# A change to a kernel

A Trainium2 kernel in raw Bass. Each change is traced through the code before it is run; then its result is given, and at the end why.

## The inputs

From the reference program:

~~~python
kernel_name = 'mk_adaln_d2_jaxref_r8_f7e1dc'
~~~

The reference program's inputs, by name, type and shape:

~~~text
L0_attn_hidden_states: float32 [2, 1024, 256]
L0_attn_in_proj_w: float32 [1024, 256]
L0_attn_conv_w: float32 [512, 4]
L0_attn_conv_b: float32 [512]
L0_attn_x_proj_w: float32 [48, 512]
L0_attn_dt_proj_w: float32 [512, 16]
L0_attn_dt_proj_b: float32 [512]
L0_attn_A_log: float32 [512, 16]
L0_attn_D: float32 [512]
L0_attn_out_proj_w: float32 [256, 512]
L0_ffn_router_w: float32 [8, 256]
L0_ffn_gate_w: float32 [8, 688, 256]
L0_ffn_up_w: float32 [8, 688, 256]
L0_ffn_down_w: float32 [8, 256, 688]
L0_c: float32 [2, 256]
L0_wmod: float32 [256, 1536]
L1_attn_Wq: float32 [3, 256, 256]
L1_attn_Wk: float32 [3, 256, 256]
L1_attn_Wv: float32 [3, 256, 256]
L1_attn_fc_w: float32 [256, 256]
L1_attn_fc_b: float32 [256]
L1_ffn_norm1_w: float32 [256]
L1_ffn_norm2_w: float32 [256]
L1_ffn_wq: float32 [256, 2048]
L1_ffn_wk: float32 [256, 512]
L1_ffn_wv: float32 [256, 512]
L1_ffn_wo: float32 [2048, 256]
L1_ffn_gate_w: float32 [256, 8]
L1_ffn_w1: float32 [8, 256, 512]
L1_ffn_w3: float32 [8, 256, 512]
L1_ffn_w2: float32 [8, 512, 256]
L1_c: float32 [2, 256]
L1_wmod: float32 [256, 1536]
~~~

## The kernel

This version passes the check below. Parts that the changes do not touch are left out, as marked.

~~~python
from contextlib import ExitStack, contextmanager
import numpy as np
import concourse.bass as bass
from concourse import mybir
P = 128
F32 = mybir.dt.float32
BF16 = mybir.dt.bfloat16
F32R = mybir.dt.float32r
I32 = mybir.dt.int32
U32 = mybir.dt.uint32
ALU = mybir.AluOpType
ACT = mybir.ActivationFunctionType
AX_X = mybir.AxisListType.X
B, L, D = 2, 1024, 256
NT = B * L // P
TB = L // P
KC = D // P
EPS = 1e-5
DI, NS, DTR, DC = 512, 16, 16, 4
CD = DI // P
# ... lines 21 to 25 left out
SA, CA, GA, SB, CB, GB = range(6)
class Own:
    def __init__(self, eng, sem):
        self.eng, self.sem, self.base, self.n = eng, sem, 0, 0
    def mark(self, ins):
        ins.then_inc(self.sem, 1)
        self.n += 1
    def wait(self):
        self.eng.wait_ge(self.sem, self.base + self.n)
# ... lines 35 to 49 left out
def flat(ap):
    return ap.rearrange("p a b -> p (a b)")
def dve_rstd(dve, own, src, nrm, g, turn, rms, landed=None):
    st, mean, var, sd, rstd, t = nrm
# ... lines 54 to 75 left out
    st, mean, var, sd, rstd, t = nrm
# ... lines 77 to 81 left out
def over(ap, n):
    p, d = ap.shape
    return ap.rearrange("p (a d) -> p a d", a=1).to_broadcast([p, n, d])
def modvec(mod, b, which):
    return mod[:, ds(b), ds(which * D, D)].rearrange("p a d -> p (a d)")
def modulation(nc, g, c_in, wmod, c_next, wmod_next, hidden, ident_in):
    ctx = ExitStack()
    with ctx:
        sb = lambda n, s, d=F32: ctx.enter_context(nc.sbuf_tensor(f"m_{n}", s, d))
        def sem(n):
            s = ctx.enter_context(nc.semaphore(f"m_{n}"))
            g.spent.append(s)
            return s
# ... lines 95 to 98 left out
        s_mm, s_raw, s_own, s_row, s_rowed, s_fit, s_kept = (sem(n) for n in ("mm", "raw", "own", "row", "rowed", "fit", "kept"))
        mod, ps = g.mod, g.ps
# ... lines 101 to 168 left out
def mamba(nc, g, w_in, conv_w, conv_b, xproj, dtw, dtb, a_log, dskip, w_out):
    ctx = ExitStack()
    with ctx:
        sb = lambda n, s, d=F32: ctx.enter_context(nc.sbuf_tensor(f"mb_{n}", s, d))
        x, mod, ps, ident, nrm = g.x, g.mod, g.ps, g.ident, g.nrm
        def sem(n):
            s = ctx.enter_context(nc.semaphore(f"mb_{n}"))
            g.spent.append(s)
            return s
        st, mean, var, sd, rstd, t_unused = nrm
        BK = B * CD
        NIT = BK * NS
        bb, dg = sb("bb", [P, NS, L]), sb("dg", [P, NS, L])
        ud = sb("ud", [P, 2, 2, L])
# ... lines 183 to 212 stand in the diff
        s_cout = sem("cout")
        s_zero, s_zfill, s_dgout, s_relu = sem("zero"), sem("zfill"), sem("dgout"), sem("relu")
        s_ud, s_xz, s_gout = [sem("ud0"), sem("ud1")], sem("xz"), sem("gout")
        s_bb, s_dgin = [sem(f"bb{q}") for q in range(NS // 2)], [sem(f"dgin{q}") for q in range(NS // 2)]
        s_da, s_dbx, s_h, s_tp, s_ht, s_y = sem("da"), sem("dbx"), sem("h"), sem("tp"), sem("ht"), sem("y")
        s_skip, s_gated, s_gin, s_op, s_res = sem("skip"), sem("gated"), sem("gin"), sem("op"), sem("res")
# ... lines 219 to 226 stand in the diff
            loads = [(cw[:, :, :], conv_w.rearrange("(k p) n -> p k n", p=P)), (cb[:, :], conv_b), (db[:, :], dtb),
                     (dsk[:, :], dskip), (am[:, :, :], a_log.rearrange("(k p) n -> p k n", p=P)),
                     (wx, xproj.rearrange("(k p) n -> p k n", p=P)), (wdt, dtw)]
            for dst, src in loads:
# ... lines 231 to 280 stand in the diff
                if kk > 0:
                    sp.wait_ge(s_gated, kk)
                    sp.dma_start(d_g[kk - 1], xz[:, 0, :]).then_inc(s_gout, 16)
                    sp.wait_ge(s_gout, 16 * kk)
                sp.dma_start(xz[:, 0, :], d_xa[kk]).then_inc(s_xz, 16)
                sp.dma_start(xz[:, 1, :], d_z[kk]).then_inc(s_xz, 16)
            def load_rows(b, q):
                if b > 0:
                    sp.wait_ge(s_dbx, (b * CD - 1) * NS + 2 * q + 2)
                with nc.allow_non_contiguous_dma(reason="one row for all partitions"):
# ... lines 291 to 324 stand in the diff
                        load_diag(1, q - 1)
                    load_ud(kk + 1)
                    load_diag(1, NS // 2 - 1)
                elif kk + 1 < BK:
# ... lines 329 to 335 left out
                    sp.dma_start(gt[b][k], d_g[b * CD + k]).then_inc(s_gin, 16)
            sp.wait_ge(s_gin, 16 * BK)
# ... lines 338 to 400 stand in the diff
                for half in range(2):
                    cut = slice(half * 512, (half + 1) * 512)
                    dve.scalar_tensor_tensor(xz[:, 0, cut], xz[:, 0, cut], dsk[:, kk % CD:kk % CD + 1], ps[:, 6 + half, :],
                                             ALU.mult, ALU.add).then_inc(s_skip, 1)
            for at in range(NIT):
# ... lines 406 to 411 stand in the diff
                if n == 1 and kk > 0:
                    skip(kk - 1)
            skip(BK - 1)
            dve.wait_ge(s_skip, 2 * BK)
            dve.tensor_tensor(xz[:, 0, :], xz[:, 0, :], xz[:, 1, :], ALU.mult).then_inc(s_gated, 1)
            dve.wait_ge(s_tp, 2 * NIT)
            for j in range(NT):
                dve.wait_ge(s_op, j + 1)
                if j >= 2:
                    dve.wait_ge(s_res, j - 1)
                own(dve.tensor_tensor(tmp[:, j % 2, :], ps[:, j % 8, 0:D], mod[:, j // TB, GA * D:(GA + 1) * D], ALU.mult))
                dve.tensor_tensor(x[:, j, :], x[:, j, :], tmp[:, j % 2, :], ALU.add).then_inc(s_res, 1)
        @block.scalar
        def _(act):
            act.wait_ge(s_in, 16 * 7)
# ... lines 427 to 512 stand in the diff
            decay(0)
            decay(1)
            for at in range(NIT):
                for half in range(2):
                    act.wait_ge(s_tp, 2 * at + half + 1)
                    if at >= 2:
                        act.wait_ge(s_y, at - 1)
                    act.activation(hts[:, at % 2, half * 512:(half + 1) * 512], ps[:, 4 + half, :], ACT.Copy).then_inc(s_ht, 1)
                if at + 2 < NIT:
                    decay(at + 2)
# ... lines 523 to 538 stand in the diff
                    pool.wait_ge(s_h, at - 1)
                pool.tensor_tensor(dbx[:, at % 2, :], ud[:, kk % 2, 0, :], bb[:, n, :], ALU.mult).then_inc(s_dbx, 1)
                if n == 3 and kk > 0:
                    pool.wait_ge(s_skip, 2 * kk)
# ... lines 543 to 615 stand in the diff
                    if at >= 1:
                        pe.wait_ge(s_ht, 2 * (at - 1) + half + 1)
                    for q in range(4):
                        c = (4 * half + q) * P
                        tr = pe.transpose(ps[:, 4 + half, q * P:(q + 1) * P], h[:, at % 2, c:c + P], ident[:, :])
# ... lines 621 to 630 stand in the diff
                        pe.wait_ge(s_skip, 2 * kk - 1 + half)
                    for q in range(4):
                        c = (4 * half + q) * P
                        mm = pe.matmul(ps[:, 6 + half, q * P:(q + 1) * P], hts[:, at % 2, c:c + P], dg[:, n, c:c + P],
                                       start=(n == 0 and q == 0), stop=(n == NS - 1), skip_group_check=True)
                mm.then_inc(s_y, 1)
# ... lines 637 to 651 left out
class Carve:
    def __init__(self, ap):
        self.ap, self.at = ap, 0
    def __call__(self, shape, dtype=F32):
# ... lines 656 to 658 left out
        words = n // 2 if dtype == BF16 else n
# ... lines 660 to 667 left out
def spread(ap, n):
    p, d = ap.shape
    return ap.rearrange("p (d a) -> p d a", a=1).to_broadcast([p, d, n])
# ... lines 671 to 675 left out
def moe(nc, g, layer, F, router, gate_w, up_w, down_w, hs=None, norm_w=None, out=None, ahead=()):
    ctx = ExitStack()
    with ctx:
        sb = lambda n, s, d=F32: ctx.enter_context(nc.sbuf_tensor(f"e{layer}_{n}", s, d))
        sem = lambda n: g.moe_sems[n]
        x, mod, ps, ident = g.x, g.mod, g.ps, g.ident
# ... lines 682 to 684 left out
        NF = len(FCH)
        FULL = F // P
        HALF = NF // 2
        S = SLOT_TILES
        W = D + EXP
        RING = 4
        NG = NT // 4
# ... lines 692 to 694 left out
        xn = g.raw[:, 0:NT * W].rearrange("p (a b) -> p a b", a=NT)
# ... lines 696 to 706 left out
        xT, hT = c([2, KC * P]), c([2, NF * P])
# ... lines 708 to 715 left out
        cmpt, idv, id1, pad = c([S, EXP - 1]), c([2, S]), c([S]), c([S])
# ... lines 717 to 732 left out
        modT = sb("modT", [P, 4 * KC]) if hs is None else None
        nwb = sb("nwb", [P, D]) if norm_w is not None else None
        res = scr.rearrange("p (a b) -> p a b", a=NT)
        rows = nc.dram_tensor(f"e{layer}_rows", [ROWS + P, W], F32, kind="Internal").ap()
        acc = nc.dram_tensor(f"e{layer}_acc", [ROWS + P, D], F32, kind="Internal").ap()
        s_in, s_acc, s_rows, s_pad = sem("in"), sem("acc"), sem("rows"), sem("pad")
        s_w = [sem(f"w{e}") for e in range(EXP)]
        s_own, s_nrm, s_xn, s_wt = sem("own"), sem("nrm"), sem("xn"), sem("wt")
        s_cols, s_modT, s_res = sem("cols"), sem("modT"), sem("res")
        s_tr, s_xT, s_lg, s_lgT, s_bt = sem("tr"), sem("xT"), sem("lg"), sem("lgT"), sem("bt")
# ... lines 743 to 746 left out
        s_thp, s_hts, s_y, s_ys, s_end = sem("thp"), sem("hts"), sem("y"), sem("ys"), sem("end")
# ... lines 748 to 751 left out
        def _(sp):
# ... lines 753 to 772 left out
            with nc.allow_non_contiguous_dma(reason="8 weights of a token"):
                sp.dma_start(rows[0:ROWS, D:W].rearrange("(j p) d -> p j d", p=P), xn[:, :, D:W]).then_inc(s_rows, 16)
            sp.dma_start(rows[ROWS:ROWS + P, :], xn[:, 0, :]).then_inc(s_rows, 16)
            for e in range(2, EXP):
                if e == 3:
# ... lines 778 to 784 stand in the diff
                sp.dma_start(dst, src).then_inc(landed, 16)
            sp.wait_ge(s_add, 16 * S)
            if out is not None:
                sp.dma_start(out, acc[0:ROWS, :]).then_inc(s_end, 16)
# ... lines 789 to 801 stand in the diff
                pool.indirect_dma_start(xin[:, i % RING, :], None, rows[:, :],
# ... lines 803 to 817 left out
        def _(act):
# ... lines 819 to 822 left out
            for r in range(NG):
# ... lines 824 to 828 left out
                for k in range(KC):
                    if hs is None:
                        q = (r // (NG // B)) * 2 * KC + k
                        ins = act.activation(xTg[:, r % 2, k, :], ps[:, 2 * (r % 2) + k, :], ACT.Identity,
# ... lines 833 to 966 left out
        def _(dve):
            own = Own(dve, s_own)
            st, mean, var, sd, rstd, t = nrm
            if hs is None:
                dve_rstd(dve, own, x, nrm, g, 1, False)
                for j in range(NT):
                    ins = dve.tensor_scalar(xn[:, j, 0:D], x[:, j, :], mean[:, j:j + 1], rstd[:, j:j + 1], ALU.subtract, ALU.mult)
# ... lines 974 to 979 left out
            else:
# ... lines 981 to 983 left out
                for j in range(NT):
                    if j == TB:
                        norm.inverse(1, 1)
                    ins = dve.scalar_tensor_tensor(xn[:, j, 0:D], hs[:, j, :], rstd[:, j:j + 1], nwb[:, :], ALU.mult, ALU.mult)
# ... lines 988 to 994 left out
            if hs is None:
                for b in range(B):
                    h = xn[:, b * TB:(b + 1) * TB, 0:D]
                    dve.wait_ge(s_tr, (b + 1) * NG // B)
# ... lines 999 to 1004 stand in the diff
            own(dve.tensor_copy(lg, ps[:, 6, 0:P].rearrange("p (j e) -> p e j", e=EXP)))
# ... lines 1006 to 1038 left out
            own.wait()
            own(dve.tensor_scalar(tilef[:, :], slotf[:, :], 1.0 / P, 0.5 / P - 0.5, ALU.mult, ALU.add))
            own(dve.tensor_scalar(tilef[:, :], tilef[:, :], 12582912.0, -12582912.0, ALU.add, ALU.add))
            own.mark(dve.scalar_tensor_tensor(inf[:, :], tilef[:, :], -float(P), slotf[:, :], ALU.mult, ALU.add))
# ... lines 1043 to 1049 stand in the diff
            for k in range(2):
                own.mark(dve.tensor_tensor(v[:, 1, k * NT:(k + 1) * NT, :], oht[:, k * NT:(k + 1) * NT, :], spread(jcol, S), ALU.mult))
            own.wait()
# ... lines 1053 to 1110 left out
        self.dve, self.own, self.g, self.hs = dve, own, g, hs
# ... lines 1112 to 1114 left out
    def spread(self, b, rms):
        dve, own = self.dve, self.own
        st, mean, var, sd, rstd, t = self.g.nrm
        c = slice(b * TB, (b + 1) * TB)
        own.wait()
        own(dve.tensor_tensor(mean[:, c], st[:, c, 1], st[:, c, 4], ALU.add))
        own(dve.tensor_tensor(t[:, c], st[:, c, 1], st[:, c, 4], ALU.subtract))
        own(dve.scalar_tensor_tensor(t[:, c], t[:, c], 0.25, t[:, c], ALU.mult, ALU.mult))
        own(dve.tensor_tensor(var[:, c], st[:, c, 2], st[:, c, 5], ALU.add))
        own(dve.scalar_tensor_tensor(var[:, c], var[:, c], 1.0 / D, t[:, c], ALU.mult, ALU.add))
        own(dve.tensor_scalar(mean[:, c], mean[:, c], 0.5, None, ALU.mult))
        if rms:
            own(dve.tensor_tensor(t[:, c], mean[:, c], mean[:, c], ALU.mult))
            own(dve.tensor_tensor(var[:, c], var[:, c], t[:, c], ALU.add))
        dve.tensor_scalar(var[:, c], var[:, c], EPS, None, ALU.add).then_inc(self.g.s_var, 1)
    def inverse(self, b, turn):
        dve, own = self.dve, self.own
        st, mean, var, sd, rstd, t = self.g.nrm
# ... lines 1133 to 1140 left out
        mean, rstd = self.g.nrm[1], self.g.nrm[4]
# ... lines 1142 to 1146 left out
        ins = self.dve.tensor_tensor(h, h, over(self.g.mod[:, j0 // TB, which * D:(which + 1) * D], n), op)
        self.own(ins)
    def scaled(self, dst, j0, n, nwb):
        rstd = self.g.nrm[4]
# ... lines 1151 to 1161 left out
class Ahead:
    AHEAD = 4
    def __init__(self, ctx, nc, g, hs):
        sb = lambda n, s, d=F32: ctx.enter_context(nc.sbuf_tensor(f"h_{n}", s, d))
        sem = lambda n: ctx.enter_context(nc.semaphore(f"h_{n}"))
        self.hs = hs
        self.hT, self.wh = ([sb(n + half, shape, F32R) for half in ("hi", "lo")] for n, shape in (("hT", [P, KC, L]), ("wh", [P, KC, WC])))
# ... lines 1169 to 1173 left out
        at, part = 0, {}
# ... lines 1175 to 1201 left out
        sb = lambda n, s, d=F32: ctx.enter_context(nc.sbuf_tensor(f"a1_{n}", s, d))
        sem = lambda n: ctx.enter_context(nc.semaphore(f"a1_{n}"))
        x, mod, ps, ident, hs = g.x, g.mod, g.ps, g.ident, pre.hs
# ... lines 1205 to 1210 left out
        late_hT = [sb("hT" + half, [P, KC, L], F32R) for half in ("hi", "lo")]
# ... lines 1212 to 1222 left out
        s_fc, s_own, s_xn, s_fold, s_gafb = sem("fc"), sem("own"), sem("xn"), sem("fold"), sem("gafb")
# ... lines 1224 to 1276 left out
        def pair(n):
            return flat(ps[:, 2 * (n % 2):2 * (n % 2) + 2, :])
# ... lines 1279 to 1386 left out
            def product(n):
                act.wait_ge(s_prod, n + 1)
                if n >= 4:
                    act.wait_ge(s_wl, n - 3)
                act.activation(flat(wf[:, n % 4, :, :]), ps[:, product_bank(n), :], ACT.Copy, scale=1.0 if n % 2 == 0 else 1.0 / AH).then_inc(s_wf, 1)
                act.wait_ge(s_wf, n + 1)
                act.activation(wm[HI][:, n, :, :], wf[:, n % 4, :, :], ACT.Copy).then_inc(s_wh, 1)
# ... lines 1394 to 1584 left out
        sb = lambda n, s, d=F32: ctx.enter_context(nc.sbuf_tensor(f"a2_{n}", s, d))
        sem = lambda n: ctx.enter_context(nc.semaphore(f"a2_{n}"))
        x, mod, ps, ident = g.x, g.mod, g.ps, g.ident
        SCALE = 1.0 / float(np.sqrt(HD))
        nrm, hs, nwb, w_s, cos, sin, mask, ident_b = g.nrm, pre.hs, pre.nwb, pre.w_s, pre.cos, pre.sin, pre.mask, pre.ident_b
# ... lines 1590 to 1592 left out
        hT, wh = pre.hT, pre.wh
# ... lines 1594 to 1599 left out
        product = pre.cos.rearrange("p (a d) -> p a d", a=4)
# ... lines 1601 to 1677 left out
        bank = {t: (4, 5)[r % 2] for t, r in ring_at.items()}
        home, earlier, holds, at = {}, {}, {}, 0
# ... lines 1680 to 1687 left out
        def pair(n, w=L, p=slice(0, P)):
            first = home[unit_at[n]]
            return flat(ps[p, first:first + -(-w // 512), :])[:, 0:w]
# ... lines 1691 to 1730 left out
                dve.sem_inc(s["res"], 1)
# ... lines 1732 to 1828 left out
                    dve.tensor_tensor(hs[:, c, :], ps[:, bank[what, u, i, h], 0:D], hs[:, c, :], ALU.add).then_inc(s["hs"], 1)
# ... lines 1830 to 2029 left out
        g.mod = ctx.enter_context(nc.sbuf_tensor("mod", [P, B, 6 * D], F32))
        g.ident = ctx.enter_context(nc.sbuf_tensor("ident", [P, P], F32))
        g.ps = ctx.enter_context(nc.psum_tensor("ps", [P, 8, 512], F32))
# ... lines 2033 to 2047 left out
            hs = hsctx.enter_context(nc.sbuf_tensor("hs", [P, NT, D], F32))
# ... lines 2049 to 2061 left out
    xp = a["L0_attn_x_proj_w"]
# ... lines 2063 to 2103 left out
~~~

## The check

Each version is built for the chip and then run in the instruction-level simulator with its race detector on. The run must end, and the outputs must be finite and agree with the reference within bounds. A version can fail by a data race, a semaphore race, a deadlock, NaN or inf, wrong values, a read of memory that it has not written, or a refusal by the build. The simulator fills memory that was never written with NaN and refuses most reads of bytes that still belong to an earlier tile. The race detector takes semaphore waits and drains, with what follows from them, as order. Queue order serves between TensorE's matmuls and transposes, except in the row-tile case below; on another engine it does not order a compute instruction's write after an earlier compute instruction's read, whatever the distance. It also counts as data races, when nothing orders them, two engines on one PSUM bank and 32-partition quadrant, reads included; two matmuls from different row tiles of one tiling mode into one bank and quadrant; and two Pool instructions in which different Q7 cores both read or both write the same 16 partitions, the cores being counted from each operand's start partition. A wait on an engine's compute instruction covers its earlier compute instructions. Most reads of SBUF or PSUM bytes last written under another tensor's name are refused, padding included.

## Change 1, to the kernel above

~~~diff
--- before.py
+++ after.py
@@ -183,30 +183,32 @@
         xz, h, dbx, hts = sb("xz", [P, 2, L]), sb("h", [P, 2, L]), sb("dbx", [P, 2, L]), sb("hts", [P, 2, L])
         cw, cb, db, dsk = sb("cw", [P, CD, DC]), sb("cb", [P, CD]), sb("db", [P, CD]), sb("dsk", [P, CD])
         am = sb("am", [P, CD, NS])
-        ct = sb("ct", [P, TB * NS])
-        xn = bb[:, 0:2, :].rearrange("p a (t d) -> p (a t) d", d=D)
-        hT = [bb[:, 2:4, :], bb[:, 4:6, :]]
-        win = bb[:, 6:8, :]
-        xa = [bb[:, 8:12, :], bb[:, 12:16, :]]
-        dtv, abs_v = [bb[:, 0:4, :], bb[:, 4:8, :]], [dg[:, 12:16, :], bb[:, 8:12, :]]
-        zeros = dg[:, NS - 1, :]
-        words = ud[:, :, :, :].rearrange("p a b l -> p (a b l)")
-        XPW = L + DC - 1
-        xp = words[:, 0:2 * XPW].rearrange("p (a l) -> p a l", a=2)
-        wx = words[:, 2 * L + 64:2 * L + 64 + CD * 80].rearrange("p (k n) -> p k n", k=CD)
-        wdt = words[0:DTR, 3 * L:3 * L + DI]
-        xc, zr = h[:, :, :], xz[:, :, :]
+        two = lambda area: area.rearrange("p a (t d) -> p (a t) d", d=D)
+        xn = [two(dg[:, 0:2, :]), two(dg[:, 4:6, :])]
+        hT = [dg[:, 2:4, :], bb[:, 12:14, :]]
+        win = bb[:, 14:16, :]
+        xa = [[bb[:, 8 + k, :] for k in range(CD)], [dg[:, 12 + k, :] for k in range(CD)]]
+        dtv = [[ud[:, 0, 1, :]] + [bb[:, 4 + k, :] for k in range(1, CD)], [dg[:, 8 + k, :] for k in range(CD)]]
+        uv = [[ud[:, 0, 0, :]] + xa[0][1:], xa[1]]
+        abs_v = [[bb[:, k, :] for k in range(CD)], [dg[:, 4 + k, :] for k in range(CD)]]
+        zeros = dbx[:, 0, :]
+        zr = [xz[:, 0, :], xz[:, 1, :], dbx[:, 0, :], dbx[:, 1, :], h[:, 0, :], h[:, 1, :], xz[:, 0, :], xz[:, 1, :]]
+        words = ud[:, 1, :, :].rearrange("p b l -> p (b l)")
+        wx = words[:, 0:CD * 80].rearrange("p (k n) -> p k n", k=CD)
+        wdt = words[0:DTR, 512:512 + DI]
+        modT = sb("modT", [P, 4 * KC])
+        xc = h[:, :, :]
         xd = [hts[0:80, 0, :], hts[0:80, 1, :]]
         gt = [[bb[:, k, :] for k in range(CD)], [bb[:, 4 + k, :] for k in range(CD - 1)] + [xz[:, 0, :]]]
         wout = bb[:, 7, :].rearrange("p (k n) -> p k n", k=CD)
         tmp = h[:, 0, 0:2 * D].rearrange("p (a d) -> p a d", a=2)
         dram = lambda n, s: nc.dram_tensor(f"mb_{n}", s, F32, kind="Internal").ap()
         d_u, d_dt, d_xa, d_z, d_g = (dram(n, [BK, P, L]) for n in ("du", "ddt", "dxa", "dz", "dgat"))
-        d_b, d_c, d_dg = dram("db_rows", [B, NS, L]), dram("dc_rows", [NS, L]), dram("ddiag", [NS, P, L])
-        s_in, s_win, s_own, s_am, s_pad = sem("in"), sem("win"), sem("own"), sem("am"), sem("pad")
-        s_xn, s_tr, s_ip, s_ev = sem("xn"), sem("tr"), sem("ip"), sem("ev")
+        d_b, d_c, d_dg = dram("db_rows", [B, NS, L]), dram("dc_rows", [B, NS, L]), dram("ddiag", [NS, P, L])
+        s_in, s_win, s_own, s_am = sem("in"), sem("win"), sem("own"), sem("am")
+        s_cols, s_modT, s_xn, s_tr, s_hT, s_ip = sem("cols"), sem("modT"), sem("xn"), sem("tr"), sem("hT"), sem("ip")
         s_tap, s_conv, s_xa, s_z = sem("tap"), sem("conv"), sem("xa"), sem("z")
-        s_dbl, s_xd, s_ctp, s_ct, s_dg = sem("dbl"), sem("xd"), sem("ctp"), sem("ct"), sem("dg")
+        s_dbl, s_xd = sem("dbl"), sem("xd")
         s_dt, s_abs, s_exp, s_log, s_sp, s_u = sem("dt"), sem("abs"), sem("exp"), sem("log"), sem("sp"), sem("u")
         s_zout, s_uout = [sem("zout0"), sem("zout1")], [sem("uout0"), sem("uout1")]
         s_xaout, s_dtout, s_bout = [sem("xaout0"), sem("xaout1")], [sem("dtout0"), sem("dtout1")], sem("bout")
@@ -219,8 +221,9 @@
         block = ctx.enter_context(nc.Block())
         def pair(i):
             return flat(ps[:, 2 * i:2 * i + 2, :])
-        def dt_pair(b, k):
-            return (3, 2, 0, 1)[k] if b == 1 else 3
+        PAIR = {"x": (2, 3, 0, 2, 3, 0, 2, 3), "dt": (1, 0, 1, 0, 3, 1, 0, 2), "z": (3, 1, 0, 2, 3, 1, 0, 2), "narrow": (1, 2)}
+        def ud_landed(kk):
+            return 32 * (kk // 2 + kk % 2)
         @block.sync
         def _(sp):
             sp.dma_start(win, w_in.rearrange("(k p) n -> p k n", p=P)).then_inc(s_win, 16)
@@ -231,50 +234,40 @@
                 sp.dma_start(dst, src).then_inc(s_in, 16)
             sp.wait_ge(s_zero, 1)
             sp.dma_start(d_dg.rearrange("n p l -> p n l"), over(zeros, NS)).then_inc(s_zfill, 16)
-            def spill_z(b, k):
-                sp.wait_ge(s_z, 2 * (b * CD + k) + 2)
-                sp.dma_start(d_z[b * CD + k], zr[:, k % 2, :]).then_inc(s_zout[k % 2], 16)
+            def spill_z(i):
+                sp.wait_ge(s_z, i + 1)
+                sp.dma_start(d_z[i], zr[i]).then_inc(s_zout[i // CD], 16)
             def spill_xa(b, k):
                 sp.wait_ge(s_xa, b * CD + k + 1)
-                sp.dma_start(d_xa[b * CD + k], xa[b][:, k, :]).then_inc(s_xaout[b], 16)
+                sp.dma_start(d_xa[b * CD + k], xa[b][k]).then_inc(s_xaout[b], 16)
             def spill_rows(b):
                 sp.wait_ge(s_xd, b + 1)
+                sp.dma_start(d_c[b], xd[b][32:48, :]).then_inc(s_cout, 16)
                 sp.dma_start(d_b[b], xd[b][64:80, :]).then_inc(s_bout, 16)
-                if b == 1:
-                    sp.dma_start(d_c, xd[b][32:48, :]).then_inc(s_cout, 16)
             def spill_steps(b, k):
                 sp.wait_ge(s_sp, b * CD + k + 1)
-                sp.dma_start(d_dt[b * CD + k], dtv[b][:, k, :]).then_inc(s_dtout[b], 16)
+                sp.dma_start(d_dt[b * CD + k], dtv[b][k]).then_inc(s_dtout[b], 16)
                 sp.wait_ge(s_u, b * CD + k + 1)
-                sp.dma_start(d_u[b * CD + k], xa[b][:, k, :]).then_inc(s_uout[b], 16)
-            for k in range(CD):
-                spill_xa(0, k)
-            for k in range(CD):
-                spill_z(0, k)
-            spill_rows(0)
-            for k in range(CD):
-                spill_xa(1, k)
-            spill_z(1, 0)
-            spill_steps(0, 0)
-            spill_z(1, 1)
-            spill_rows(1)
-            spill_steps(0, 1)
-            spill_z(1, 2)
-            spill_steps(0, 2)
-            spill_z(1, 3)
-            spill_steps(0, 3)
-            def place_words():
+                sp.dma_start(d_u[b * CD + k], uv[b][k]).then_inc(s_uout[b], 16)
+            def place_words(b):
                 flat_dg = d_dg.rearrange("n p l -> n (p l)")
                 sp.wait_ge(s_zfill, 16)
-                sp.wait_ge(s_cout, 16)
+                sp.wait_ge(s_cout, 16 * (b + 1))
                 with nc.allow_non_contiguous_dma(reason="only the diagonals"):
                     for q in range(TB):
                         sp.dma_start(flat_dg[:, q * P:q * P + (P - 1) * (L + 1) + 1:L + 1],
-                                     d_c[:, q * P:(q + 1) * P]).then_inc(s_dgout, 16)
+                                     d_c[b, :, q * P:(q + 1) * P]).then_inc(s_dgout, 16)
             def load_ud(kk):
-                if kk >= 2:
+                if kk == 1:
+                    sp.wait_ge(s_relu, BK)
+                    sp.wait_ge(s_uout[0], 16 * (CD - 1))
+                    sp.wait_ge(s_dtout[0], 16 * (CD - 1))
+                else:
                     sp.wait_ge(s_dbx, (kk - 1) * NS)
                     sp.wait_ge(s_da, (kk - 1) * NS)
+                if kk == CD:
+                    sp.wait_ge(s_uout[1], 16 * CD)
+                    sp.wait_ge(s_dtout[1], 16 * CD)
                 sp.dma_start(ud[:, kk % 2, 0, :], d_u[kk]).then_inc(s_ud[kk % 2], 16)
                 sp.dma_start(ud[:, kk % 2, 1, :], d_dt[kk]).then_inc(s_ud[kk % 2], 16)
             def load_xz(kk):
@@ -291,34 +284,72 @@
                     sp.dma_start(bb[:, 2 * q:2 * q + 2, :], d_b[b, 2 * q:2 * q + 2, :].rearrange(
                         "(a n) l -> a n l", a=1).to_broadcast([P, 2, L])).then_inc(s_bb[q], 16)
             def load_diag(b, q):
-                sp.wait_ge(s_y, (b * CD - 1) * NS + 2 * q + 2)
+                if b > 0:
+                    sp.wait_ge(s_y, (b * CD - 1) * NS + 2 * q + 2)
                 sp.dma_start(dg[:, 2 * q:2 * q + 2, :], d_dg[2 * q:2 * q + 2].rearrange("n p l -> p n l")).then_inc(s_dgin[q], 16)
-            sp.wait_ge(s_dtout[0], 16 * CD)
-            sp.wait_ge(s_uout[0], 16 * CD)
-            load_ud(0)
+            for k in range(CD):
+                spill_xa(0, k)
+            spill_xa(1, 0)
+            spill_rows(0)
+            spill_xa(1, 1)
+            place_words(0)
+            spill_xa(1, 2)
+            spill_xa(1, 3)
+            sp.wait_ge(s_tr, 4)
+            sp.wait_ge(s_dgout, 16 * TB)
+            load_diag(0, 0)
+            spill_rows(1)
+            for k in range(1, CD):
+                spill_steps(0, k)
+            sp.wait_ge(s_u, CD)
             sp.wait_ge(s_bout, 16 * B)
             load_rows(0, 0)
             load_rows(0, 1)
-            for k in range(CD):
-                spill_steps(1, k)
+            sp.wait_ge(s_ip, BK + CD)
+            load_diag(0, 1)
+            sp.wait_ge(s_dtout[0], 16 * (CD - 1))
+            load_rows(0, 2)
+            load_rows(0, 3)
+            sp.wait_ge(s_xaout[0], 16 * CD)
+            sp.wait_ge(s_uout[0], 16 * (CD - 1))
+            load_rows(0, 4)
+            load_rows(0, 5)
+            spill_z(0)
+            spill_z(1)
+            spill_steps(1, 0)
+            spill_z(2)
+            spill_z(3)
+            spill_steps(1, 1)
+            spill_z(4)
+            spill_steps(1, 2)
+            spill_z(5)
+            spill_steps(1, 3)
+            sp.wait_ge(s_log, BK)
+            sp.wait_ge(s_sp, BK)
+            load_diag(0, 2)
+            load_diag(0, 3)
+            spill_z(6)
+            spill_z(7)
+            sp.wait_ge(s_dtout[1], 16 * CD)
+            load_diag(0, 4)
+            load_diag(0, 5)
+            sp.wait_ge(s_xaout[1], 16 * CD)
+            sp.wait_ge(s_uout[1], 16 * CD)
+            load_diag(0, 6)
+            load_diag(0, 7)
+            sp.wait_ge(s_ip, 2 * BK)
+            load_rows(0, 6)
+            load_rows(0, 7)
+            load_ud(1)
             for b in range(B):
-                sp.wait_ge(s_xaout[b], 16 * CD)
-            for q in (4, 5):
-                load_rows(0, q)
-            sp.wait_ge(s_dtout[1], 16 * CD)
-            for q in (2, 3):
-                load_rows(0, q)
-            sp.wait_ge(s_uout[1], 16 * CD)
-            for q in (6, 7):
-                load_rows(0, q)
-            for q in range(2):
-                sp.wait_ge(s_zout[q], 16 * CD)
-            load_ud(1)
+                sp.wait_ge(s_zout[b], 16 * CD)
             load_xz(0)
-            place_words()
+            for q in range(NS // 2):
+                sp.wait_ge(s_dgin[q], 16)
+            place_words(1)
             for kk in range(1, BK):
                 if kk == CD:
-                    sp.wait_ge(s_dgout, 16 * TB)
+                    sp.wait_ge(s_dgout, 32 * TB)
                     load_rows(1, 0)
                     for q in range(1, NS // 2):
                         load_rows(1, q)
@@ -338,63 +369,53 @@
         @block.vector
         def _(dve):
             own = Own(dve, s_own)
-            dve.memset(xp[:, :, 0:DC - 1], 0.0).then_inc(s_pad, 1)
             def normalised(b):
-                if b > 0:
-                    dve.wait_ge(s_tr, 4 * b)
                 for j in range(TB):
                     c = b * TB + j
-                    own.mark(dve.tensor_scalar(xn[:, j, :], x[:, c, :], mean[:, c:c + 1], rstd[:, c:c + 1],
-                                               ALU.subtract, ALU.mult))
-                own.wait()
-                own(dve.tensor_tensor(xn, xn, over(mod[:, b, CA * D:(CA + 1) * D], TB), ALU.mult))
-                dve.tensor_tensor(xn, xn, over(mod[:, b, SA * D:(SA + 1) * D], TB), ALU.add).then_inc(s_xn, 1)
-            def conv(b, k):
-                dve.wait_ge(s_tap, b * CD + k + 1)
+                    ins = dve.tensor_scalar(xn[b][:, j, :], x[:, c, :], mean[:, c:c + 1], rstd[:, c:c + 1], ALU.subtract, ALU.mult)
+                ins.then_inc(s_xn, 1)
+            def conv(i):
+                k = i % CD
+                dve.wait_ge(s_tap, i + 1)
                 for tap in range(DC - 1):
-                    ins = dve.scalar_tensor_tensor(xc[:, k % 2, :], xp[:, k % 2, tap:tap + L], cw[:, k, tap:tap + 1],
-                                                   xc[:, k % 2, :], ALU.mult, ALU.add)
+                    late = DC - 1 - tap
+                    ins = dve.scalar_tensor_tensor(xc[:, i % 2, late:L], pair(PAIR["x"][i])[:, 0:L - late], cw[:, k, tap:tap + 1],
+                                                   xc[:, i % 2, late:L], ALU.mult, ALU.add)
                     if tap < DC - 2:
                         own(ins)
                     else:
                         ins.then_inc(s_conv, 1)
-            def split_xd(b):
-                dve.wait_ge(s_dbl, b + 1)
-                dve.tensor_copy(xd[b], flat(ps[0:80, 4:6, :])).then_inc(s_xd, 1)
-            def columns():
-                dve.wait_ge(s_ctp, 1)
-                dve.tensor_copy(ct[:, :], ps[:, 4, 0:TB * NS]).then_inc(s_ct, 1)
-            def relu(b, k):
-                dve.wait_ge(s_dt, b * CD + k + 1)
-                if b == 0 and k == 0:
-                    dve.wait_ge(s_ip, 16)
-                dve.tensor_scalar(dtv[b][:, k, :], pair(dt_pair(b, k)), db[:, k:k + 1], 0.0, ALU.add, ALU.max).then_inc(s_relu, 1)
-            def steps(b, k):
-                i = b * CD + k
+            def relu(i):
+                dve.wait_ge(s_dt, i + 1)
+                dve.tensor_scalar(dtv[i // CD][i % CD], pair(PAIR["dt"][i]), db[:, i % CD:i % CD + 1], 0.0,
+                                  ALU.add, ALU.max).then_inc(s_relu, 1)
+            def steps(i):
+                b, k = i // CD, i % CD
                 dve.wait_ge(s_log, i + 1)
                 dve.wait_ge(s_relu, i + 1)
-                own(dve.tensor_tensor(dtv[b][:, k, :], dtv[b][:, k, :], abs_v[b][:, k, :], ALU.add))
+                own(dve.tensor_tensor(dtv[b][k], dtv[b][k], abs_v[b][k], ALU.add))
                 dve.sem_inc(s_sp, 1)
                 dve.wait_ge(s_xaout[b], 16 * CD)
-                dve.tensor_tensor(xa[b][:, k, :], dtv[b][:, k, :], xa[b][:, k, :], ALU.mult).then_inc(s_u, 1)
+                dve.tensor_tensor(uv[b][k], dtv[b][k], xa[b][k], ALU.mult).then_inc(s_u, 1)
             normalised(0)
+            dve.wait_ge(s_cols, 1)
+            dve.tensor_copy(modT[:, :].rearrange("p (a b) -> p a b", b=1),
+                            ps[:, 6:8, :].rearrange("p a (q c) -> p (a q) c", c=P)[:, :, 0:1]).then_inc(s_modT, 1)
             normalised(1)
-            for k in range(CD):
-                conv(0, k)
-            split_xd(0)
-            conv(1, 0)
-            columns()
-            for k in range(CD - 1):
-                relu(0, k)
-                conv(1, k + 1)
-            relu(0, CD - 1)
-            split_xd(1)
-            for k in range(CD):
-                steps(0, k)
-            for k in range(CD):
-                relu(1, k)
-            for k in range(CD):
-                steps(1, k)
+            for i in range(6):
+                conv(i)
+            relu(0)
+            conv(6)
+            relu(1)
+            conv(7)
+            relu(2)
+            relu(3)
+            dve.wait_ge(s_dbl, 2)
+            dve.tensor_copy(xd[1], flat(ps[0:80, 2 * PAIR["narrow"][1]:2 * PAIR["narrow"][1] + 2, :])).then_inc(s_xd, 1)
+            for i in range(CD, BK):
+                relu(i)
+            for i in range(BK):
+                steps(i)
             def skip(kk):
                 dve.wait_ge(s_y, (kk + 1) * NS)
                 dve.wait_ge(s_xz, 32 * (kk + 1))
@@ -406,6 +427,8 @@
                 kk, n = at // NS, at % NS
                 dve.wait_ge(s_da, at + 1)
                 dve.wait_ge(s_dbx, at + 1)
+                if at == 0:
+                    dve.wait_ge(s_zout[1], 16 * CD)
                 if at >= 2:
                     dve.wait_ge(s_tp, 2 * (at - 1))
                 dve.tensor_tensor_scan(h[:, at % 2, :], pair(at % 2), dbx[:, at % 2, :], 0.0, ALU.mult, ALU.add).then_inc(s_h, 1)
@@ -427,86 +450,79 @@
             act.activation(am[:, :, :], am[:, :, :], ACT.Exp).then_inc(s_am, 1)
             act.wait_ge(s_am, 1)
             act.activation(am[:, :, :], am[:, :, :], ACT.Copy, scale=-1.0).then_inc(s_am, 1)
-            act.wait_ge(s_pad, 1)
+            act.wait_ge(s_modT, 1)
             def rows_of(b):
                 for q in range(4):
                     act.wait_ge(s_tr, 4 * b + q + 1)
-                    act.activation(hT[b][:, q // 2, (q % 2) * 512:(q % 2) * 512 + 512], ps[:, (b * 20 + q) % 4, :],
-                                   ACT.Copy).then_inc(s_ev, 1)
-            def activated(b, k):
-                act.wait_ge(s_conv, b * CD + k + 1)
-                act.activation(xa[b][:, k, :], xc[:, k % 2, :], ACT.Silu).then_inc(s_xa, 1)
-            def inner(b, c):
-                i = b * CD + c
-                if i >= 2:
-                    act.wait_ge(s_conv, i - 1)
-                for t in range(2):
-                    ticket = b * 20 + 4 + 2 * c + t
-                    act.wait_ge(s_ip, b * 16 + 2 * c + t + 1)
-                    act.activation(xp[:, c % 2, DC - 1 + t * 512:DC - 1 + (t + 1) * 512], ps[:, ticket % 4, :],
-                                   ACT.Copy).then_inc(s_ev, 1)
+                    col = b * 2 * KC + q // 2
+                    act.activation(hT[b][:, q // 2, (q % 2) * 512:(q % 2) * 512 + 512], ps[:, q if b == 0 else 2 + q % 2, :],
+                                   ACT.Identity, bias=modT[:, col + KC:col + KC + 1], scale=modT[:, col:col + 1]).then_inc(s_hT, 1)
+            def tap(i):
+                k = i % CD
+                act.wait_ge(s_ip, i + 1)
                 if i >= 2:
                     act.wait_ge(s_xa, i - 1)
-                act.wait_ge(s_ev, ticket + 1)
-                act.activation(xc[:, c % 2, :], xp[:, c % 2, DC - 1:], ACT.Identity, bias=cb[:, c:c + 1],
-                               scale=cw[:, c, DC - 1:DC]).then_inc(s_tap, 1)
-            def gates(b, k):
-                i = b * CD + k
-                if i >= 2:
-                    act.wait_ge(s_zout[k % 2], 16 * (i // 2))
-                for t in range(2):
-                    ticket = b * 20 + 12 + 2 * k + t
-                    act.wait_ge(s_ip, b * 16 + 8 + 2 * k + t + 1)
-                    act.activation(zr[:, k % 2, t * 512:(t + 1) * 512], ps[:, ticket % 4, :], ACT.Silu).then_inc(s_ev, 1)
-                act.wait_ge(s_ev, ticket + 1)
-                act.sem_inc(s_z, 2)
-            def absolute(b, k):
-                act.wait_ge(s_relu, b * CD + k + 1)
-                if b == 0 and k == 0:
+                act.activation(xc[:, i % 2, :], pair(PAIR["x"][i]), ACT.Identity, bias=cb[:, k:k + 1],
+                               scale=cw[:, k, DC - 1:DC]).then_inc(s_tap, 1)
+            def activated(i):
+                act.wait_ge(s_conv, i + 1)
+                act.activation(xa[i // CD][i % CD], xc[:, i % 2, :], ACT.Silu).then_inc(s_xa, 1)
+            def absolute(i):
+                act.wait_ge(s_relu, i + 1)
+                act.activation(abs_v[i // CD][i % CD], pair(PAIR["dt"][i]), ACT.Abs, bias=db[:, i % CD:i % CD + 1]).then_inc(s_abs, 1)
+            def softened(b):
+                for i in range(b * CD, (b + 1) * CD):
+                    act.wait_ge(s_abs, i + 1)
+                    act.activation(abs_v[b][i % CD], abs_v[b][i % CD], ACT.Exp, scale=-1.0).then_inc(s_exp, 1)
+                for i in range(b * CD, (b + 1) * CD):
+                    act.wait_ge(s_exp, i + 1)
+                    act.activation(abs_v[b][i % CD], abs_v[b][i % CD], ACT.Ln, bias=1.0).then_inc(s_log, 1)
+            def gate(i):
+                act.wait_ge(s_ip, BK + i + 1)
+                if i == 0:
                     act.wait_ge(s_zfill, 16)
-                if b == 1 and k == 0:
-                    act.wait_ge(s_uout[0], 16 * CD)
-                act.activation(abs_v[b][:, k, :], pair(dt_pair(b, k)), ACT.Abs, bias=db[:, k:k + 1]).then_inc(s_abs, 1)
-            def falling(b):
-                for k in range(CD):
-                    act.wait_ge(s_abs, b * CD + k + 1)
-                    act.activation(abs_v[b][:, k, :], abs_v[b][:, k, :], ACT.Exp, scale=-1.0).then_inc(s_exp, 1)
-            def log1p(b):
-                for k in range(CD):
-                    act.wait_ge(s_exp, b * CD + k + 1)
-                    act.activation(abs_v[b][:, k, :], abs_v[b][:, k, :], ACT.Ln, bias=1.0).then_inc(s_log, 1)
+                    act.wait_ge(s_xa, BK)
+                if i == 6:
+                    act.wait_ge(s_zout[0], 16 * CD)
+                act.activation(zr[i], pair(PAIR["z"][i]), ACT.Silu).then_inc(s_z, 1)
             rows_of(0)
-            for k in range(CD):
-                inner(0, k)
-                if k > 0:
-                    activated(0, k - 1)
-            activated(0, CD - 1)
-            for k in range(CD):
-                gates(0, k)
+            tap(0)
+            tap(1)
+            activated(0)
+            tap(2)
             rows_of(1)
-            inner(1, 0)
-            for k in range(1, CD):
-                inner(1, k)
-                activated(1, k - 1)
-                absolute(0, k - 1)
-            activated(1, CD - 1)
-            gates(1, 0)
-            absolute(0, CD - 1)
-            falling(0)
-            log1p(0)
-            for k in range(1, CD):
-                gates(1, k)
-            for k in range(CD):
-                absolute(1, k)
-            falling(1)
-            log1p(1)
-            act.wait_ge(s_relu, BK)
+            activated(1)
+            tap(3)
+            activated(2)
+            tap(4)
+            activated(3)
+            tap(5)
+            activated(4)
+            act.wait_ge(s_dbl, 1)
+            act.activation(xd[0], flat(ps[0:80, 2 * PAIR["narrow"][0]:2 * PAIR["narrow"][0] + 2, :]), ACT.Copy).then_inc(s_xd, 1)
+            tap(6)
+            activated(5)
+            absolute(0)
+            tap(7)
+            activated(6)
+            absolute(1)
+            activated(7)
+            absolute(2)
+            absolute(3)
+            softened(0)
+            for i in range(CD, BK):
+                absolute(i)
+            softened(1)
+            for i in range(BK):
+                gate(i)
             act.wait_ge(s_am, 2)
-            act.wait_ge(s_ev, 40)
+            act.wait_ge(s_z, BK)
             def decay(at):
                 kk, n = at // NS, at % NS
-                if n == 0:
-                    act.wait_ge(s_ud[kk % 2], 32 * (kk // 2 + 1))
+                if at == 0:
+                    act.wait_ge(s_sp, 1)
+                elif n == 0:
+                    act.wait_ge(s_ud[kk % 2], ud_landed(kk))
                 if at >= 2:
                     act.wait_ge(s_h, at - 1)
                 act.activation(pair(at % 2), ud[:, kk % 2, 1, :], ACT.Exp, scale=am[:, kk % CD, n:n + 1]).then_inc(s_da, 1)
@@ -523,16 +539,13 @@
         @block.gpsimd
         def _(pool):
             pool.memset(zeros, 0.0).then_inc(s_zero, 1)
-            pool.wait_ge(s_ct, 1)
-            for n in range(NS):
-                if n == 12:
-                    pool.wait_ge(s_sp, CD)
-                pool.tensor_tensor(dg[:, n, :].rearrange("p (q c) -> p q c", q=TB), over(ident[:, :], TB),
-                                   spread(ct[:, n::NS], P), ALU.mult).then_inc(s_dg, 1)
             for at in range(NIT):
                 kk, n = at // NS, at % NS
-                if n == 0:
-                    pool.wait_ge(s_ud[kk % 2], 32 * (kk // 2 + 1))
+                if at == 0:
+                    pool.wait_ge(s_u, 1)
+                    pool.wait_ge(s_zout[0], 16 * CD)
+                elif n == 0:
+                    pool.wait_ge(s_ud[kk % 2], ud_landed(kk))
                 if kk % CD == 0 and n % 2 == 0:
                     pool.wait_ge(s_bb[n // 2], 16 * (kk // CD + 1))
                 if at >= 2:
@@ -543,73 +556,104 @@
                     pool.tensor_tensor(xz[:, 0, :], xz[:, 0, :], xz[:, 1, :], ALU.mult).then_inc(s_gated, 1)
         @block.tensor
         def _(pe):
+            def columns():
+                for b in range(B):
+                    for q, which in enumerate((CA, SA)):
+                        for k in range(KC):
+                            n = (b * 2 + q) * KC + k
+                            tr = pe.transpose(ps[:, 6 + n // 4, (n % 4) * P:(n % 4 + 1) * P],
+                                              mod[:, b, which * D + k * P:which * D + (k + 1) * P], ident[:, :])
+                tr.then_inc(s_cols, 1)
             def turned(b):
                 pe.wait_ge(s_xn, b + 1)
                 for q in range(4):
-                    ticket = b * 20 + q
-                    if ticket >= 4:
-                        pe.wait_ge(s_ev, ticket - 3)
+                    if b > 0:
+                        pe.wait_ge(s_hT, 4 + q - 1 if q >= 2 else 4)
                     for j in range(4):
-                        tr = pe.transpose(ps[:, ticket % 4, j * P:(j + 1) * P],
-                                          xn[:, 4 * (q % 2) + j, (q // 2) * P:(q // 2 + 1) * P], ident[:, :])
+                        tr = pe.transpose(ps[:, q if b == 0 else 2 + q % 2, j * P:(j + 1) * P],
+                                          xn[b][:, 4 * (q % 2) + j, (q // 2) * P:(q // 2 + 1) * P], ident[:, :])
                     tr.then_inc(s_tr, 1)
-            def projected(b, e0, e1):
-                if e0 == 0:
+            def product(b, c, at):
+                for t in range(2):
+                    for k in range(KC):
+                        mm = pe.matmul(ps[:, 2 * at + t, :], win[:, k, c * P:(c + 1) * P], hT[b][:, k, t * 512:(t + 1) * 512],
+                                       start=(k == 0), stop=(k == KC - 1))
+                mm.then_inc(s_ip, 1)
+            def inner(i):
+                if i >= 3:
+                    pe.wait_ge(s_conv, i - 2)
+                if i == 0:
                     pe.wait_ge(s_win, 16)
-                    pe.wait_ge(s_ev, b * 20 + 4)
-                for e in range(e0, e1):
-                    ticket = b * 20 + 4 + e
-                    pe.wait_ge(s_ev, ticket - 3)
-                    c, t = e // 2, e % 2
-                    for k in range(KC):
-                        mm = pe.matmul(ps[:, ticket % 4, :], win[:, k, c * P:(c + 1) * P], hT[b][:, k, t * 512:(t + 1) * 512],
-                                       start=(k == 0), stop=(k == KC - 1))
-                    mm.then_inc(s_ip, 1)
-            def narrow(b):
-                if b > 0:
-                    pe.wait_ge(s_ct, 1)
-                for k in range(CD):
-                    pe.wait_ge(s_xa, b * CD + k + 1)
-                    for t in range(2):
-                        mm = pe.matmul(ps[0:80, 4 + t, :], wx[:, k, :], xa[b][:, k, t * 512:(t + 1) * 512],
-                                       start=(k == 0), stop=(k == CD - 1))
-                mm.then_inc(s_dbl, 1)
-            def columns():
-                pe.wait_ge(s_xd, 1)
-                for q in range(TB):
-                    tr = pe.transpose(ps[:, 4, q * NS:(q + 1) * NS], xd[0][32:48, q * P:(q + 1) * P], ident[32:48, 32:48])
-                tr.then_inc(s_ctp, 1)
-            def steps(b, k):
+                    pe.wait_ge(s_hT, 4)
+                if i == CD:
+                    pe.wait_ge(s_hT, 8)
+                if i == 1:
+                    pe.wait_ge(s_modT, 1)
+                product(i // CD, i % CD, PAIR["x"][i])
+            def gated(i):
+                if i < CD:
+                    pe.wait_ge(s_abs, (CD + 1, CD + 2, CD + 3, CD + 4)[i])
+                    pe.wait_ge(s_relu, (CD + 1, CD + 2, CD + 3, CD + 4)[i])
+                else:
+                    pe.wait_ge(s_z, i - CD + 1)
+                product(i // CD, CD + i % CD, PAIR["z"][i])
+            def narrow(b, k):
+                if b == 0 and k == 0:
+                    pe.wait_ge(s_in, 16 * 7)
+                    pe.wait_ge(s_hT, 8)
                 if b == 1 and k == 0:
-                    pe.wait_ge(s_xd, 2)
-                if b == 1 and k >= 2:
-                    pe.wait_ge(s_ev, 34 + 2 * k)
-                elif b * CD + k >= 1:
-                    pe.wait_ge(s_abs, min(b * CD + k, CD))
+                    pe.wait_ge(s_conv, 7)
+                pe.wait_ge(s_xa, b * CD + k + 1)
                 for t in range(2):
-                    mm = pe.matmul(ps[:, 2 * dt_pair(b, k) + t, :], wdt[:, k * P:(k + 1) * P],
+                    mm = pe.matmul(ps[0:80, 2 * PAIR["narrow"][b] + t, :], wx[:, k, :], xa[b][k][:, t * 512:(t + 1) * 512],
+                                   start=(k == 0), stop=(k == CD - 1))
+                if k == CD - 1:
+                    mm.then_inc(s_dbl, 1)
+            def steps(i):
+                b, k = i // CD, i % CD
+                pe.wait_ge(s_xd, b + 1)
+                if i == 1:
+                    pe.wait_ge(s_conv, 6)
+                elif i == CD:
+                    pe.wait_ge(s_conv, 8)
+                elif i in (2, 3):
+                    pe.wait_ge(s_abs, i - 1)
+                    pe.wait_ge(s_relu, i - 1)
+                elif i in (5, 6):
+                    pe.wait_ge(s_abs, i - 2)
+                    pe.wait_ge(s_relu, i - 2)
+                for t in range(2):
+                    mm = pe.matmul(ps[:, 2 * PAIR["dt"][i] + t, :], wdt[:, k * P:(k + 1) * P],
                                    xd[b][0:DTR, t * 512:(t + 1) * 512], start=True, stop=True)
                 mm.then_inc(s_dt, 1)
+            columns()
             turned(0)
-            projected(0, 0, 16)
+            inner(0)
+            inner(1)
+            inner(2)
             turned(1)
-            projected(1, 0, 2)
-            pe.wait_ge(s_in, 16 * 7)
-            narrow(0)
-            projected(1, 2, 4)
-            columns()
-            steps(0, 0)
-            for k in range(1, CD):
-                projected(1, 2 * k + 2, 2 * k + 4)
-                steps(0, k)
-            projected(1, 10, 12)
-            narrow(1)
-            projected(1, 12, 14)
-            projected(1, 14, 16)
-            for k in range(CD):
-                steps(1, k)
-            pe.wait_ge(s_abs, BK)
-            pe.wait_ge(s_relu, BK)
+            inner(3)
+            inner(4)
+            narrow(0, 0)
+            narrow(0, 1)
+            inner(5)
+            narrow(0, 2)
+            narrow(0, 3)
+            inner(6)
+            steps(0)
+            inner(7)
+            steps(1)
+            narrow(1, 0)
+            narrow(1, 1)
+            steps(2)
+            narrow(1, 2)
+            steps(3)
+            narrow(1, 3)
+            for i in range(CD, BK):
+                steps(i)
+            for i in range(BK):
+                gated(i)
+            pe.wait_ge(s_z, BK)
             def turn_state(at):
                 pe.wait_ge(s_h, at + 1)
                 for half in range(2):
@@ -621,10 +665,8 @@
                     tr.then_inc(s_tp, 1)
             def sum_state(at):
                 kk, n = at // NS, at % NS
-                if kk == 0 and n == 0:
-                    pe.wait_ge(s_dg, NS)
-                if kk == CD and n % 2 == 0:
-                    pe.wait_ge(s_dgin[n // 2], 16)
+                if kk % CD == 0 and n % 2 == 0:
+                    pe.wait_ge(s_dgin[n // 2], 16 * (kk // CD + 1))
                 for half in range(2):
                     pe.wait_ge(s_ht, 2 * at + half + 1)
                     if n == 0 and kk > 0:
@@ -778,7 +820,7 @@
                     sp.wait_ge(s_xin[0], 16)
                 weights(e)
                 if e == 2 and hs is not None:
-                    sp.wait_ge(s_res, NG)
+                    sp.wait_ge(s_res, 1)
                     sp.dma_start(acc[0:ROWS, :].rearrange("(j p) d -> p j d", p=P), x[:, :, :]).then_inc(s_acc, 16)
             sp.wait_ge(s_rows, 16 * 3)
             for dst, src, landed in ahead:
@@ -789,13 +831,6 @@
                 sp.wait_ge(s_end, 16)
         @block.gpsimd
         def _(pool):
-            if hs is not None:
-                for r in range(NG // B, NG):
-                    four = slice(4 * r, 4 * r + 4)
-                    at = 2 * (r - NG // B)
-                    pool.tensor_tensor(res[:, four, :], hs[:, four, :], over(mod[:, r // (NG // B), GB * D:(GB + 1) * D], 4), ALU.mult).then_inc(s_res, 1)
-                    pool.wait_ge(s_res, at + 1)
-                    pool.tensor_tensor(x[:, four, :], x[:, four, :], res[:, four, :], ALU.add).then_inc(s_res, 1)
             pool.wait_ge(s_rows, 16 * 3)
             pool.wait_ge(s_ids, 1)
             def gather(i):
@@ -999,6 +1034,13 @@
                     own(dve.tensor_tensor(h, h, over(mod[:, b, CB * D:(CB + 1) * D], TB), ALU.mult))
                     ins = dve.tensor_tensor(h, h, over(mod[:, b, SB * D:(SB + 1) * D], TB), ALU.add)
                 ins.then_inc(s_xn, 1)
+            if hs is not None:
+                for r in range(NG // B, NG):
+                    four = slice(4 * r, 4 * r + 4)
+                    own(dve.tensor_tensor(res[:, four, :], hs[:, four, :],
+                                          over(mod[:, r // (NG // B), GB * D:(GB + 1) * D], 4), ALU.mult))
+                    ins = dve.tensor_tensor(x[:, four, :], x[:, four, :], res[:, four, :], ALU.add)
+                ins.then_inc(s_res, 1)
             col = lambda ap: ap.rearrange("p (e j) -> p e j", e=EXP)
             byj = lambda ap: ap.rearrange("p e j -> p j e")
             dve.wait_ge(s_bt, NG)
@@ -1043,7 +1085,7 @@
             if hs is None:
                 dve.wait_ge(s_acc, 16)
             else:
-                dve.wait_ge(s_res, NG)
+                dve.wait_ge(s_res, 1)
             dve.tensor_tensor(oht[:, :, :], over(row40, 2 * NT), spread(tilef[:, :], S), ALU.is_equal).then_inc(s_oht, 1)
             own.wait()
             dve.wait_ge(s_oht, 1)
~~~

### Trace

1. The hunks, in order:
   - Buffers: `xn`, `hT`, `win`, `xa`, `dtv`, `uv`, `abs_v`, `zeros`, `zr`, `wx` and `wdt` move among `bb`, `dg`, `ud`, `dbx`, `h`, `xz`. `ct` goes, `modT` comes, and `d_c` gains a batch axis.
   - `PAIR` and `ud_landed`: new PSUM schedule over pairs 0 to 3, new `s_ud` counts.
   - Sync queue: new spill and load order. `load_ud(0)` goes, and `place_words` and `load_diag` run for both batches.
   - Vector: `normalised`, `conv`, `relu`, `steps`, plus a wait on `s_zout[1]` at the scan.
   - Scalar: `rows_of`, `tap`, `gate`, `decay`.
   - Pool: the diagonal products go.
   - Tensor: `columns`, `turned`, `inner`, `narrow`, `steps`, `gated`, `sum_state`.
   - `moe`: the residual moves from Pool to Vector, and `s_res` is waited at 1.

2. `modT`. Is the column layout right? `n = (b * 2 + q) * KC + k` puts CA at b*4+k and SA at b*4+2+k. `rows_of` uses `scale=modT[:, col:col + 1]` with col = b*4+q//2 and bias at col+2. They match. The copy takes column 0 of eight 128-wide blocks in banks 6 and 7 after `s_cols` 1. `inner(1)`, the first later user of pair 3, waits `s_modT` 1.

3. PSUM for the first stage. `turned(0)` fills banks 0-3 and `inner(0)` uses pair 2 after `s_hT` 4. `inner(2)` takes pair 0, already evacuated under that wait. `turned(1)` uses banks 2,3,2,3 with waits 4,4,5,6; 5 means `rows_of(1)` q=0 has read bank 2, and 6 covers bank 3. x pairs are (2,3,0,2,3,0,2,3), reuse distance 3. `s_conv` i-2 gives 1 at i=3, 3 at i=5 and 5 at i=7, each the completed conv of i-3. Conv follows the Scalar tap through `s_tap`, so the two readers of a bank do not overlap.

4. PSUM for the dt, narrow and z stages.
   - narrow(0) is on pair 1 after `s_hT` 8.
   - steps(0) is on pair 1 after `s_xd` 1; steps(1) on pair 0 after conv(5), `s_conv` 6.
   - narrow(1) is on pair 2 after `s_conv` 7.
   - steps(2) and steps(3) wait abs/relu 1 and 2.
   - steps(4) is on pair 3 after `s_conv` 8.
   - steps(5) and steps(6) wait 3 and 4, the completed steps(2) and steps(3).
   - steps(7) is on pair 2 after `s_xd` 2.
   - gated(0..3) on pairs 3,1,0,2 wait 5,6,7,8, exactly the last dt owners. gated(4..7) wait `s_z` 1..4.
   - Do Vector and Scalar read a dt pair together? `absolute` waits `s_relu` i+1, so no.

5. Conv values. tap 0 has late 3 and adds x[t-3]·cw[0]; tap 2 has late 1. The missing left part is the zero padding. Each in-place pass is separated by `own(ins)`, and the slot `xc[i % 2]` is reused only after `s_xa` i-1.

6. Does the setup deadlock? Scalar reaches `s_dbl` 1 after activated(4). Tensor needs `s_xa` 4 and inner(5) needs `s_conv` 3, all earlier. Vector relu(0) needs steps(0), which follows inner(6) (`s_conv` 4) and `s_xd` 1. conv(6) needs tap(6), queued before absolute(0). absolute(1) needs relu(1), which needs steps(1) at `s_conv` 6. narrow(1,2) needs activated(6), steps(3) needs absolute(1), and narrow(1,3) needs activated(7). Vector then waits `s_dbl` 2. No cycle.

7. Can `s_xd` be met by the wrong increment? Scalar makes the first, Vector the second. Vector's is behind `s_dbl` 2, which is behind steps(0)'s wait on `s_xd` 1. They are ordered.

8. Sync loads over old tenants.
   - `load_diag(0,0)` over xn[0]: `s_tr` 4. `load_diag(0,1)` over hT[0]: `s_ip` 12 = 8 inner + 4 gated.
   - dg 4-7 (abs_v[1]): `s_sp` 8. dg 8-11: `s_dtout[1]` 64, with `s_u` 8 from spill_steps. dg 12-15: `s_xaout[1]` and `s_uout[1]` 64.
   - bb 0-3: `s_u` 4. bb 4-7: `s_dtout[0]` 48, three spills since k starts at 1. bb 8-11: `s_xaout[0]` 64 and `s_uout[0]` 48. bb 12-15: `s_ip` 16.
   - ud slot 1 over wx and wdt: `s_relu` 8, after all dt matmuls.

   absolute(4) overwrites xn[1] after `s_relu` 5, which follows turned(1) through `s_dt`.

9. ud slot 0 for kk 0 is written in place: decay(0) waits `s_sp` 1, Pool waits `s_u` 1. `d_u[0]` and `d_dt[0]` are neither written nor read. `ud_landed` gives 32,32,64,64,96 for kk 1..5: slot 1 gets kk=1, 3, 5 and slot 0 gets kk=2, 4. The counts agree. `load_ud(4)` waits `s_uout[1]` and `s_dtout[1]`, and kk 2,3 are covered by the waits at kk 1.

10. Gates. zr goes xz0, xz1, dbx0, dbx1, h0, h1, xz0, xz1. dbx0 holds the zeros: gate(0) waits `s_zfill` 16. h0 and h1 held `xc`: gate(0) waits `s_xa` 8. gate(6) waits `s_zout[0]` 64. Pool's first dbx write waits `s_zout[0]` 64; the first scan into h waits `s_zout[1]` 64; `load_xz(0)` waits both. The sync queue spills z 0..3 before it needs anything from gate(6), so this does not close on itself.

11. Diagonals in DRAM. The first eight writes wait `s_zfill` and `s_cout` 16 and count 128. `place_words(1)` waits all eight `s_dgin` at 16 before rewriting, and reading resumes at `32 * TB` = 256. `sum_state` waits 16, then 32. The second `spill_rows` comes after `place_words(0)`, so `s_cout` 16 is unambiguous.

12. Does the Scalar write of `hts[:, 1]` at step 1 race with the `d_c[1]` DMA, which reads xd[1]? `s_cout` 32 is waited only in `place_words(1)`. However, `d_c[1]` is issued just before `d_b[1]` on the same queue, with the same 16-partition shape and so the same engines. The Trainium skill, under DMA, states that when a later descriptor of one engine's queue completes, an earlier one has finished reading. `s_bout` 32 precedes the row loads, `s_bb`, `s_dbx`, `s_h`, `s_tp` and that write. The read is ordered by this chain; how the detector models it is the remaining risk.

13. `moe`. r takes 2 and 3; each product is waited by `own`, the slots differ, and the last add increments `s_res` once. Both printed waits are now 1. Does `res` in `scr` meet another tenant? Pool formerly wrote it with no order against the lg and slot work until `s_res`; the oht write still waits `s_res`. Vector reaches the residual before `s_bt`, and nothing printed before it needs `acc`. Pool's gathers still wait `s_rows` and `s_ids`.

14. Operands: Pool touches no PSUM. Conv has one PSUM tensor input. Semaphores and space shrink: `ct` of 512 bytes goes and `modT` of 32 bytes comes.

15. No fault is found. The riskiest new access is the reuse of `hts` over the C-row DMA, closed by the queue's read order and `s_bout` 32. Next is in-place ud slot 0, closed by `s_sp` 1 and `s_u` 1. The forecast is a pass.

Verdict before the run: it passes the check (chance of passing: 85 in 100).

### Result

The version passed the check.

## Why change 1 passed

A near version failed with a data race:

~~~text
PsumBankConflict: PSUM bank conflict (core 0): Activation READ(ps) and the earlier DVE READ(ps) both use PSUM bank 2, partitions 0-31, and nothing orders them: the earlier instruction is DVE instruction #76 and engine Activation is only synchronized with DVE instructions through #75.
[cut]
~~~

From that version to this one:

~~~diff
--- before.py
+++ after.py
@@ -469,5 +469,5 @@
                 act.activation(xa[i // CD][i % CD], xc[:, i % 2, :], ACT.Silu).then_inc(s_xa, 1)
             def absolute(i):
-                act.wait_ge(s_dt, i + 1)
+                act.wait_ge(s_relu, i + 1)
                 act.activation(abs_v[i // CD][i % CD], pair(PAIR["dt"][i]), ACT.Abs, bias=db[:, i % CD:i % CD + 1]).then_inc(s_abs, 1)
             def softened(b):
~~~

The easiest place to break is the dt stage. Vector's `relu` and Scalar's `absolute` both read `pair(PAIR["dt"][i])`, and the matmuls of `steps` satisfy `s_dt` for both engines at once. The line that keeps them apart is `act.wait_ge(s_relu, i + 1)`: the increment sits on `relu` itself, so Scalar starts only after Vector has read the pair.

The near version had `act.wait_ge(s_dt, i + 1)` there. That orders both readers after Tensor but not against each other. The message reports a Scalar read and an earlier Vector read in bank 2, with Scalar synchronized with Vector only through #75 while the read is #76. Bank 2 belongs to pair 1, and `PAIR["dt"][0]` is 1, so the pair is likely `relu(0)` and `absolute(0)`. The message does not name them.

The deciding rule is in the check's statement, the message and the PSUM page alike: two engines on one bank and quadrant conflict, reads against reads included. The page records `PSUM_COLLISION` on trn2 for ScalarE-read with VectorE-read. This kernel's near version on a chip: not run. The kernel before the change had the same protection, `act.wait_ge(s_relu, b * CD + k + 1)`.

The trace in hindsight. The forecast was right. Step 4 decided it by asking whether Vector and Scalar read a dt pair together and closing that with the `s_relu` i+1 wait, the line the near version lacks. Recounted: dt pairs 1,0,1,0,3,1,0,2, `ud_landed` 32,32,64,64,96, and 128 then 256 for `s_dgout`. The result settles the doubt of step 12 for the checker only: the `d_c[1]` read of `hts` before Scalar's rewrite was accepted. Why the detector accepted it is not shown. Step 13 leaned partly on left-out lines, the tenants of `scr`.

To carry over. When a rescheduled stage gives one PSUM pair to two reading engines, check that the second reader is ordered after the first reader's read, by a wait on its increment or on a later compute instruction of that engine, or by what else follows from waits and drains, since a shared wait on the producing matmul alone leaves a read-read bank conflict.
